# A change to a kernel

A Trainium2 kernel in raw Bass. Each change is traced through the code before it is run; then its result is given, and at the end why.

## The inputs

From the reference program:

~~~python
kernel_name = 'mk_seq_preln_d1_jaxref_r8_15c86d'
~~~

The reference program's inputs, by name, type and shape:

~~~text
L0_attn_x: float32 [32, 256, 128]
L0_attn_W_hg: float32 [384, 128]
L0_attn_b_hg: float32 [384]
L0_attn_W_out: float32 [128, 192]
L0_attn_b_out: float32 [128]
L0_attn_h0: float32 [192]
L0_ffn_ln1_g: float32 [128]
L0_ffn_ln1_b: float32 [128]
L0_ffn_ln2_g: float32 [128]
L0_ffn_ln2_b: float32 [128]
L0_ffn_Wq: float32 [128, 128]
L0_ffn_Wk: float32 [128, 128]
L0_ffn_Wv: float32 [128, 128]
L0_ffn_Wo: float32 [128, 128]
L0_ffn_Wg: float32 [128, 8]
L0_ffn_W1: float32 [8, 128, 512]
L0_ffn_b1: float32 [8, 512]
L0_ffn_W2: float32 [8, 512, 128]
L0_ffn_b2: float32 [8, 128]
~~~

## The kernel

This version passes the check below. Parts that the changes do not touch are left out, as marked.

~~~python
from contextlib import ExitStack
import numpy as np
import concourse.bass as bass
from concourse import mybir
ALU = mybir.AluOpType
ACT = mybir.ActivationFunctionType
AX = mybir.AxisListType
F32 = mybir.dt.float32
F16 = mybir.dt.float16
I32 = mybir.dt.int32
U32 = mybir.dt.uint32
P = 128
D = 128
NB, SL = 32, 256
T = NB * SL
NT = T // P
NG = NT // 4
NO = NT // 8
DI = 192
HC = DI // 2
HK = 64
NCH = DI // HK
H, DH = 16, 8
NE, F = 8, 512
FC = F // P
BS = 256
SEQ0 = [0, 12, 24, NB]
NP = len(SEQ0) - 1
# ... lines 29 to 33 left out
NBLK = BLK0[-1]
HN = TILE0[1]
TAB0 = [0, 2 * SEQ0[1] * SL // BS - (NE - 1)] + BLK0[2:]
NTAB = max(t1 - t0 for t0, t1 in zip(TAB0, TAB0[1:]))
NCLEAR = -(-NBLK * BS // 512)
EPS = 1e-5
MUL = 32.0
BIG = 3.0e38
C_ID = 0
C_TRI = C_ID + P
C_KEY = C_TRI + P
C_END = C_KEY + NE
def constants():
    c = np.zeros((P, C_END), np.float32)
    c[:, C_ID:C_ID + P] = np.eye(P)
    c[:, C_TRI:C_TRI + P] = np.triu(np.ones((P, P)), 1)
    c[:, C_KEY:C_KEY + NE] = NE - np.arange(NE)
    blocks = np.arange(NBLK, dtype=np.float32)[None]
    edge = np.zeros((4, 4, 2, SL), np.float16)
    edge[:, :, 1, :] = MUL
    return c, edge.reshape(4, -1), blocks
def layer_kernel(nc, x, w_hg, b_hg, w_out, b_out, h0, g1, be1, g2, be2, wq, wk, wv, wo, wg, w1, b1,
                 w2, b2, const, const_sel, const_blk, out):
    x_tok = x.rearrange("b (m p) d -> p (b m) d", p=P)
    out_tok = out.rearrange("b (m p) d -> p (b m) d", p=P)
    xs = nc.dram_tensor("expert_in", (NBLK * BS, 2 * D), F16, kind="Internal").ap()
    ys = nc.dram_tensor("expert_out", (NBLK * BS, D), F32, kind="Internal").ap()
    hl_dram = nc.dram_tensor("qk_parts", (NB, P, 4, SL), F16, kind="Internal").ap()
    ctx = ExitStack()
    with ctx:
        def sb(name, shape, dt=F32):
            return ctx.enter_context(nc.sbuf_tensor(name, shape, dt))
        def sem(name):
            return ctx.enter_context(nc.semaphore(name))
        bank = [ctx.enter_context(nc.psum_tensor(f"bank{k}", [P, 512], F32)) for k in range(8)]
# ... lines 69 to 72 left out
        X = sb("X", [P, NT, D])
        HT = sb("HT", [P, T])
        HTS = HT[:, :].bitcast(F16).rearrange("p (c t) -> p c t", c=2)
        MH = HT[:, :].rearrange("p (n d) -> p n d", d=D)
        V32 = MH
        MHL = HT[:, :].bitcast(F16).rearrange("p (n d) -> p n d", d=2 * D)
        Z = sb("Z", [P, NT, D])
# ... lines 80 to 101 left out
        QK = [sb(f"QK{s}", [P, 4, 2, SL], F16) for s in range(4)]
        VA = [sb(f"VA{s}", [P, 16, 64]) for s in range(2)]
        arena = sb("arena", [P, 8640])
        at = [0]
        def view(n, dt=F32):
            words = n if dt == F32 else n // 2
            v = arena[:, at[0]:at[0] + words]
            at[0] += words
            assert at[0] <= 8640
            return v if dt == F32 else v.bitcast(dt)
        at[0] = 6976
        whg = view(2 * 2 * DI, F16).rearrange("p (a c) -> p a c", a=2)
# ... lines 114 to 118 left out
        def gate_view(k, s):
            return zflat[:, (3 * k + s) * 512:(3 * k + s + 1) * 512]
        zg, ag, sh, gv = ([gate_view(k, s) for s in range(3)] for k in range(4))
        whg_in = zflat[:, 6144:6144 + 2 * DI]
# ... lines 123 to 131 left out
        PT = [view(512) for _ in range(8)]
        CT = view(512).rearrange("p (a t) -> p a t", a=2)
# ... lines 134 to 136 left out
        CN = view(2 * D).rearrange("p (t d) -> p t d", t=2)
        CNT = view(SL)
# ... lines 139 to 141 left out
        MT = view(512)
        lgs = [view((t1 - t0) * NE) for t0, t1 in zip(TILE0, TILE0[1:])]
        key, oh1, oh2, l2, cum = (view(HN * NE) for _ in range(5))
        by_token = [view(HN) for _ in range(9)]
# ... lines 146 to 158 left out
        XT = [wst[q // 2][:, BS * (q % 2):BS * (q % 2) + BS].bitcast(F16).rearrange("p (c t) -> p c t", c=2)
# ... lines 160 to 162 left out
        GH, GL = ([QK[s][:, 2 * k:2 * k + 2, :, :].rearrange("p a b t -> p (a b t)") for s in range(4)]
                  for k in range(2))
        YB = [view(2 * D).rearrange("p (h d) -> p h d", h=2) for _ in range(2)]
# ... lines 166 to 238 left out
        wo_done = sem("wo_done")
        x3_ready = sem("x3_ready")
        wst_in = [sem(f"wst_in{k}") for k in range(2)]
        wsplit = sem("wsplit")
# ... lines 243 to 250 left out
        lg_read = sem("lg_read")
        cnt_read = sem("cnt_read")
        xh5a = sem("xh5a")
        xh5d = sem("xh5d")
        tp5 = sem("tp5")
        mt_ready = sem("mt_ready")
        mh_ready = sem("mh_ready")
        base_ready = sem("base_ready")
        lg_done = sem("lg_done")
        tot_ready = sem("tot_ready")
        cnt_sum = sem("cnt_sum")
        dif_ready = sem("dif_ready")
        exp6 = sem("exp6")
        idx_ready = sem("idx_ready")
        tab_ready = sem("tab_ready")
        route_done = sem("route_done")
        scattered = [sem(f"scattered{k}") for k in range(NP)]
        xt_in = [sem(f"xt_in{k}") for k in range(4)]
        x7_ready = sem("x7_ready")
        hi5_ready = sem("hi5_ready")
        b1_done = sem("b1_done")
        b1_added = sem("b1_added")
        w1_own = sem("w1_own")
        id_ready = sem("id_ready")
        up_done = sem("up_done")
        gelu_done = sem("gelu_done")
        gl_ready = sem("gl_ready")
        down_done = sem("down_done")
        yb_ready = sem("yb_ready")
        yb_out = [sem(f"yb_out{k}") for k in range(2)]
        gat_in = [sem(f"gat_in{k}") for k in range(1 + NG - GRP0[1])]
        comb = sem("comb")
        o_out = [sem(f"o_out{k}") for k in range(2)]
        den_ready = sem("den_ready")
        gh_own = sem("gh_own")
        gh_act = sem("gh_act")
        cmb_own = sem("cmb_own")
        NPAR = 24
        ROUTE = [q + 4 for q in SEQ0[1:]]
        ROUTE0 = ROUTE[0]
        LAST = NO - 1
        def stats_at(b):
            return (b - 5) // 4 if b >= 5 and (b - 5) % 4 == 0 and (b - 5) // 4 < LAST else None
        def group_at(b):
            j, g = divmod(b, 4)
            return 2 * j + g if b >= 0 and g < 2 and j < LAST else None
        LEAD = 26
        def flat(ap):
            return ap.rearrange("p a d -> p (a d)")
        def tiles(buf, i):
            return buf[:, 4 * i:4 * i + 4, :]
        def octet(buf, j):
            return buf[:, 8 * j:8 * j + 8, :]
        def used(eng, sem_, n):
            if not isinstance(n, int) or n >= 1:
                eng.wait_ge(sem_, n)
        def part_of(tile):
            return sum(tile >= t for t in TILE0[1:-1])
        def blocks(eng, first, body, next_part=None, begin=1):
            begin = TAB0[1] // 4 - 1 if next_part else begin
            for b in range(first, 4 * begin):
                if next_part and b == TAB0[1] - 7:
                    next_part(1)
                body(b, b % 4)
            end = NBLK // 4 - 2
            cuts = [(TAB0[2] - 7) // 4] if next_part else []
            for p, (r0, r1) in enumerate(zip([begin] + cuts, cuts + [end])):
                if p:
                    next_part(2)
                with eng.Fori(r0, r1) as r:
                    for q in range(4):
                        body(4 * r + q, q)
            for b in range(4 * end, NBLK):
                body(b, b % 4)
        def exists(b):
            return not isinstance(b, int) or 0 <= b < NBLK
        block = ctx.enter_context(nc.Block())
        @block.sync
        def _(sp):
            def load_x(j):
                sp.dma_start(octet(X, j), x_tok[:, 8 * j:8 * j + 8, :]).then_inc(x_in[j], 16)
            def par(dst, src):
                sp.dma_start(dst, src, allow_slow_non_contiguous=True).then_inc(params_in, 16)
            def per_channel(h, col, src):
                for c, lo, hi, u, at_ in ((0, 0, 64, 0, 0), (1, 64, 96, 0, 0), (1, 0, 32, 1, 32), (2, 32, 96, 1, 0)):
                    par(col[64 * h + at_:64 * h + at_ + hi - lo, :, c:c + 1], src[lo:hi, u::2])
            def more(dst, src):
                sp.dma_start(dst, src).then_inc(more_in, 16)
# ... lines 339 to 374 left out
            def load_qk(n):
                k = n // 2
                sp.wait_ge(hl_out[k % 2], 16 * (k // 2 + 1))
                if n >= 4:
                    sp.wait_ge(st_done, 16 * (n - 4) + 16)
                else:
                    sp.wait_ge(edge_in, 64)
                for r, (q, k) in enumerate(((0, 2), (1, 2), (0, 3))):
                    sp.dma_start(QK[n % 4][r::4, :, :, :], hl_dram[n, :, q:k + 1:k - q, :]
                                 .rearrange("(m g) c t -> m g c t", g=4)).then_inc(qk_in[n % 4], 16)
# ... lines 385 to 391 left out
            def load_max(n):
                sp.wait_ge(nmt_ready, n + 1)
                sp.dma_start(QK[n % 4][31::32, :, 0, :], nmt[n % 2])\
                  .then_inc(nmt_in[n % 4], 16)
            def load_weight(k):
                if k >= 2:
                    sp.wait_ge(wsplit, 2 * (k - 1))
                e = k % NE
                if k < NE:
                    sp.dma_start(wst[k % 2][:, :], w1[e]).then_inc(wst_in[k % 2], 16)
                else:
                    sp.dma_start(wst[k % 2][:, :].rearrange("p (c f) -> p c f", c=FC),
                                 w2[e].rearrange("(c f) d -> f c d", f=P)).then_inc(wst_in[k % 2], 16)
# ... lines 405 to 413 left out
            def store_block(b, s):
                sp.wait_ge(yb_ready, b + 1)
                sp.dma_start(ys[bass.ds(b * BS, BS), :].rearrange("(h p) d -> p h d", p=P), YB[s])\
                  .then_inc(yb_out[s], 16)
            def load_block(b, q):
                sp.dma_start_transpose(XT[q], xs[bass.ds(b * BS, BS), :]).then_inc(xt_in[q], 16)
            def blocks_io(b, q):
                if exists(b + 7):
                    sp.wait_ge(up_done, b + 4)
                    load_block(b + 7, (q + 3) % 4)
                store_block(b, q % 2)
# ... lines 425 to 437 left out
        def _(pool):
            nc.gpsimd.memset(mhalf[:, :, :], -0.5).then_inc(preset, 1)
            def power(j, ready, done, n):
                pool.wait_ge(ready, j + 1)
                nc.gpsimd.tensor_tensor(rr[j % 2][:, 0:n, :], vv[j % 2][:, 0:n, :], mhalf[:, 0:n, :], ALU.pow)\
                    .then_inc(done, 1)
            def scaled(dst, src, j, n, t):
                return nc.gpsimd.tensor_scalar(dst, src, rr[j % 2][:, n, t:t + 1], nmr[j % 2][:, n, t:t + 1],
                                               ALU.mult, ALU.add)
            def power1(j):
                if j >= 2:
                    pool.wait_ge(xh1a, j - 1)
                    pool.wait_ge(xh1p, j - 1)
                power(j, norm1, rs1, 1)
            def normed1(j):
                pool.wait_ge(nmr1, j + 1)
                if j >= 2:
                    pool.wait_ge(tp1, j - 1)
                for t in range(4, 8):
                    last = scaled(xh[j % 2][:, t, :], X[:, 8 * j + t, :], j, 0, t)
                last.then_inc(xh1p, 1)
# ... lines 459 to 511 left out
            def power3(j):
                if j >= 2:
                    pool.wait_ge(z_act, 2 * j - 2)
                    pool.wait_ge(z_pool, 2 * j - 2)
                power(j, norm3, rs3, 2)
            def normed3(i):
                j = i // 2
                pool.wait_ge(nmr3, j + 1)
                if i >= 4:
                    pool.wait_ge(tp3, i - 3)
                for t in range(4):
                    k = 4 * (i % 2) + t
                    last = scaled(xh[j % 2][:, k, :], X[:, 4 * i + t, :], j, 1, k)
                last.then_inc(xh3, 1)
            def zed(i):
                j, k = i // 2, 4 * (i % 2) + 3
                scaled(Z[:, 4 * i + 3, :], X[:, 4 * i + 3, :], j, 0, k).then_inc(z_pool, 1)
# ... lines 529 to 541 left out
            def expand(b):
                pool.wait_ge(v3_ready, b // 2 + 1)
                if b >= 2:
                    pool.wait_ge(pv_done, 4 * (b - 2) + 4)
                src = V32[:, 2 * b:2 * b + 2, :].rearrange("p k (h e d) -> p (k h) e d", e=2, d=DH)
                dst = VA[b % 2][:, :, :].rearrange("p a c -> p (a c)")
                for gg in range(2):
                    last = nc.gpsimd.tensor_copy(
                        VA[b % 2][:, :, 48 * gg:48 * gg + DH], src[:, :, gg, :])
                    last.then_inc(va_ready, 1)
# ... lines 552 to 569 left out
            def small5(op, *args):
                op(*args).then_inc(ln5_own, 1)
            def moments5(j):
                T_, S_ = nc.gpsimd.tensor_tensor, nc.gpsimd.tensor_scalar
# ... lines 574 to 579 left out
                pool.wait_ge(ln5_own, 7 * j + 3)
                small5(S_, mean[0][:, :], ssum[:, :], 0.5, 0.0, ALU.mult, ALU.add)
                small5(T_, sq[:, :], sdif[:, :], sdif[:, :], ALU.mult)
                pool.wait_ge(ln5_own, 7 * j + 5)
                small5(S_, sq[:, :], sq[:, :], D / 4.0, 0.0, ALU.mult, ALU.add)
                pool.wait_ge(ln5_own, 7 * j + 6)
                small5(T_, sq[:, :], sm2[:, :], sq[:, :], ALU.add)
                pool.wait_ge(ln5_own, 7 * j + 7)
                S_(vv[0][:, 0, :], sq[:, :], 1.0 / D, EPS, ALU.mult, ALU.add).then_inc(norm5, 1)
                pool.wait_ge(norm5, j + 1)
                T_(rr[0][:, 0, :], vv[0][:, 0, :], mhalf[:, 0, :], ALU.pow).then_inc(rs5, 1)
            def normed5(j, g):
                pool.wait_ge(rs5, j + 1)
                if j >= 2:
                    pool.wait_ge(tp5, 2 * j - 2)
                    pool.wait_ge(mh_ready, j - 1)
                for t in range(4 * g, 4 * g + 4):
                    last = nc.gpsimd.tensor_scalar(xh[j % 2][:, t, :], Z[:, 8 * j + t, :], mean[0][:, t:t + 1],
                                                   rr[0][:, 0, t:t + 1], ALU.subtract, ALU.mult)
                last.then_inc(xh5, 1)
            def hi5(j):
                pool.wait_ge(va_ready, 2 * (4 * j + 4))
                pool.wait_ge(xh5, 2 * j + 2)
                nc.gpsimd.tensor_copy(octet(MHL, j)[:, :, 0:D], xh[j % 2][:, :, :]).then_inc(hi5_ready, 1)
            def lo5(j):
                pool.wait_ge(hi5_ready, j + 1)
                nc.gpsimd.tensor_tensor(octet(MHL, j)[:, :, D:2 * D], xh[j % 2][:, :, :], octet(MHL, j)[:, :, 0:D],
                                        ALU.subtract).then_inc(mh_ready, 1)
            def base(j):
                nc.gpsimd.tensor_tensor(octet(X, j), octet(X, j), octet(Z, j), ALU.add).then_inc(base_ready, 1)
            def scatter(n, k):
                pool.indirect_dma_start(xs, bass.IndirectOffsetOnAxis(idx[:, k, n:n + 1], 0),
                                        MHL[:, n, :], None).then_inc(scattered[part_of(n)], 16)
            def scatter_step(i):
                return 16 * (ROUTE0 + 4) + i * 12 // 5
            sent = [0]
            def scatter_due(before):
                i = sent[0]
                if i < 2 * HN and scatter_step(i) < before:
                    if i == 0:
                        pool.wait_ge(mh_ready, OCT0[1])
                        pool.wait_ge(idx_ready, 1)
                    pool.wait_ge(st_done, min(scatter_step(i), 16 * NB - 1) + 1)
                    scatter(i // 2, i % 2)
                    sent[0] += 1
                    return True
                return False
            for b in range(2, NB + 1):
                if b < NB:
                    expand(b)
                if b - 2 < 2 * NE:
                    split_weight(b - 2)
                j, phase = divmod(b - 6, 4)
                due = 16 * b + 5
                if 0 <= j < LAST and phase == 0:
                    moments5(j)
                    scatter_due(due)
                    normed5(j, 0)
                    scatter_due(due)
                    normed5(j, 1)
                if 0 <= j < LAST and phase == 1:
                    hi5(j)
                    scatter_due(due)
                    lo5(j)
                if 0 <= j < LAST and phase == 2:
                    base(j)
                while scatter_due(due):
                    pass
            while scatter_due(32 * NB):
# ... lines 649 to 662 left out
            pool.wait_ge(base_ready, NO)
            for p in range(NP):
                pool.wait_ge(scattered[p], 32 * (TILE0[p + 1] - TILE0[p]))
            for part in range(NP):
                for s in range(2):
                    pool.wait_ge(yb_out[s], 16 * ((BLK0[part + 1] + 1 - s) // 2))
# ... lines 669 to 675 left out
        def _(act):
            def copy(dst, src):
                return nc.scalar.activation(dst, src, ACT.Copy)
            def normed1(j):
                act.wait_ge(nmr1, j + 1)
                if j >= 2:
                    act.wait_ge(tp1, j - 1)
                for t in range(4):
                    last = nc.scalar.activation(xh[j % 2][:, t, :], X[:, 8 * j + t, :], ACT.Identity,
                                                bias=nmr[j % 2][:, 0, t:t + 1], scale=rr[j % 2][:, 0, t:t + 1])
                last.then_inc(xh1a, 1)
            def hi1(j):
                act.wait_ge(tp1, j + 1)
                for h in range(2):
                    last = copy(HTS[:, 0, 1024 * j + 512 * h:1024 * j + 512 * h + 512], bank[4 + 2 * (j % 2) + h][:, :])
                last.then_inc(xt_hi, 1)
# ... lines 692 to 706 left out
            def gates(u):
                s, c, k = u % 3, u % NCH, u % 2
                H_, G_ = bank[2 * k][:, :], bank[2 * k + 1][:, :]
                if u >= 3:
                    act.wait_ge(scan_done, 2 * (u - 2))
                act.wait_ge(hg_done, 2 * u + 1)
                nc.scalar.activation(sh[s], H_, ACT.Sigmoid, bias=bhg[:, 0, c:c + 1]).then_inc(sig_h, 1)
                act.wait_ge(hg_done, 2 * u + 2)
                nc.scalar.activation(zg[s], G_, ACT.Sigmoid, bias=bhg[:, 1, c:c + 1])
                nc.scalar.activation(ag[s], G_, ACT.Sigmoid, bias=bh2[:, 1, c:c + 1], scale=-1.0).then_inc(sig_g, 1)
            for u in range(NCH * NO):
                gates(u)
            def zed(i):
                j = i // 2
                act.wait_ge(nmr3, j + 1)
                for t in range(3):
                    k = 4 * (i % 2) + t
                    last = nc.scalar.activation(Z[:, 4 * i + t, :], X[:, 4 * i + t, :], ACT.Identity,
                                                bias=nmr[j % 2][:, 0, k:k + 1], scale=rr[j % 2][:, 0, k:k + 1])
                last.then_inc(z_act, 1)
            def hi3(i):
                act.wait_ge(tp3, i + 1)
                if i >= 2:
                    act.wait_ge(qkv_done, i - 1)
                copy(htg[i % 2][:, 0, :], bank[6 + i % 2][:, :]).then_inc(ht_hi, 1)
            def parts3(i):
                s = i % 2
                act.wait_ge(qkv_done, i + 1)
                if i >= 2:
                    act.wait_ge(hl_out[s], 16 * (i // 2))
                for c in range(2):
                    last = nc.scalar.activation(hl[s][:, :, 2 * c, :],
                                                bank[3 * s + c][:, :].rearrange("p (b t) -> p b t", b=2),
                                                ACT.Identity, bias=bqkv[:, c:c + 1])
                last.then_inc(hi_ready, 1)
                copy(V32[:, 4 * i:4 * i + 4, :], bank[3 * s + 2][:, :].rearrange("p (n d) -> p n d", d=D))\
                    .then_inc(v3_ready, 1)
# ... lines 744 to 750 left out
            def exp_step(t):
                act.wait_ge(st_done, t + 1)
                if t >= 8:
                    act.wait_ge(pv_done, t // 4 - 1)
                nc.scalar.activation(PT[t % 8], bank[3 + t % 2][:, :], ACT.Exp, scale=DH ** -0.5)\
                    .then_inc(exp_done, 1)
            def max_evac(n):
                act.wait_ge(nmt_done, n + 1)
                if n >= 2:
                    act.wait_ge(nmt_in[(n - 2) % 4], 16 * ((n - 2) // 4 + 1))
                nc.scalar.activation(nmt[n % 2], bank[7][0:H, 0:SL], ACT.Copy, scale=1.0 / MUL)\
                    .then_inc(nmt_ready, 1)
            def ctx_evac(b):
                act.wait_ge(pv_done, 4 * b + 4)
                if b:
                    act.wait_ge(ctt_done, b)
                copy(CT, bank[5][:, :].rearrange("p (a t) -> p a t", a=2)).then_inc(ct_ready, 1)
            def cnt_evac(b):
                act.wait_ge(cnt_done, b + 1)
                nc.scalar.activation(CNT, bank[6][:, 0:SL], ACT.Identity, bias=bqkv[:, 2:3]).then_inc(cnt_ready, 1)
            def mt_evac(k):
                act.wait_ge(tp5, k + 1)
                if k:
                    act.wait_ge(lg_done, k)
                nc.scalar.activation(MT, bank[6][:, :], ACT.Identity, bias=aff[:, 3:4], scale=aff[:, 2:3])\
                    .then_inc(mt_ready, 1)
            def exp_gate(part):
                act.wait_ge(dif_ready, part + 1)
                n = TILE0[part + 1] - TILE0[part]
                nc.scalar.activation(w_2[:, 0:n], dif[:, 0:n], ACT.Exp).then_inc(exp6, 1)
            for s in range(2):
                act.wait_ge(hl_out[s], 16 * NG // 2)
            max_evac(0)
            for b in range(NB + 1):
                for c in range(16):
                    if b < NB:
                        exp_step(16 * b + c)
                    if c == 0 and group_at(b - 7) is not None:
                        mt_evac(group_at(b - 7))
                    for part in range(NP - 1):
                        if c == 2 and b == ROUTE[part] + 2:
                            exp_gate(part)
                    if b > 0 and c == 3:
                        ctx_evac(b - 1)
                    if b + 1 < NB and c == 9:
                        max_evac(b + 1)
                    if b > 0 and c == 10:
                        cnt_evac(b - 1)
            act.wait_ge(tab_ready, 1)
            def gelu(b, q):
                s = q % 2
                e = act.value_load(blke[0:1, bass.ds(b, 1)], min_val=0, max_val=NE - 1)
                act.wait_ge(up_done, b + 1)
                used(act, gl_ready, b - 1)
                for c in range(FC):
                    last = nc.scalar.activation(G32[s][:, BS * c:BS * c + BS],
                                                bank[2 + 2 * s + c // 2][:, BS * (c % 2):BS * (c % 2) + BS],
                                                ACT.Gelu_apprx_tanh, bias=b1s[:, bass.ds(e * FC + c, 1)])
                last.then_inc(gelu_done, 1)
                used(act, down_done, b - 3)
                act.wait_ge(gelu_done, b + 1)
                copy(GH[q][:, 0:2 * BS], G32[s][:, 0:2 * BS]).then_inc(gh_act, 1)
            def experts(b, q):
                if exists(b + 2):
                    gelu(b + 2, (q + 2) % 4)
            def normed_last():
                act.wait_ge(nmr5, 1)
                act.wait_ge(tp5, 2 * LAST - 2)
                act.wait_ge(mh_ready, LAST - 1)
                for t in range(4):
                    last = nc.scalar.activation(xh[LAST % 2][:, t, :], Z[:, 8 * LAST + t, :], ACT.Identity,
                                                bias=nmr[1][:, 0, t:t + 1], scale=rr[1][:, 0, t:t + 1])
                last.then_inc(xh5a, 1)
            def mt_last():
                for g in range(2):
                    act.wait_ge(tp5, 2 * LAST + g + 1)
                    nc.scalar.activation(MT_last[g], bank[g][:, :], ACT.Identity, bias=aff[:, 3:4],
                                         scale=aff[:, 2:3]).then_inc(mt_ready, 1)
            def hi_last():
                act.wait_ge(xh5a, 1)
                act.wait_ge(xh5d, 1)
                copy(octet(MHL, LAST)[:, :, 0:D], xh[LAST % 2][:, :, :]).then_inc(hi5_ready, 1)
# ... lines 833 to 839 left out
            blocks(act, 2, experts, next_part=lambda p: act.wait_ge(tab_ready, p + 1))
            exp_gate(NP - 1)
        @block.vector
        def _(dve):
            V = nc.vector
            count = [0]
            def own(ins):
                ins.then_inc(dve_own, 1)
                count[0] += 1
            def settled():
                dve.wait_ge(dve_own, count[0])
            def stats(j, buf):
                for t in range(8):
                    last = V.bn_stats(mom[:, t, :], buf[:, 8 * j + t, :])
                own(last)
                settled()
# ... lines 856 to 869 left out
            def offsets(j, rs, done, n=1):
                s = j % 2
                dve.wait_ge(rs, j + 1)
                for r in range(n):
                    last = V.scalar_tensor_tensor(nmr[s][:, r, :], mean[s][:, :], -1.0, rr[s][:, r, :],
                                                  ALU.mult, ALU.mult)
                last.then_inc(done, 1)
            def moments1(j):
                dve.wait_ge(x_in[j], 16)
                stats(j, X)
                moments(j, norm1)
            def lo1(j):
                dve.wait_ge(xt_hi, j + 1)
                for h in range(2):
                    t = slice(1024 * j + 512 * h, 1024 * j + 512 * h + 512)
                    last = V.scalar_tensor_tensor(HTS[:, 1, t], HTS[:, 0, t], -1.0, bank[4 + 2 * (j % 2) + h][:, :],
                                                  ALU.mult, ALU.add)
                last.then_inc(xt_lo, 1)
# ... lines 888 to 905 left out
            def values(u):
                s, c = u % 3, u % NCH
                dve.wait_ge(sig_h, u + 1)
                V.scalar_tensor_tensor(gv[s], bank[2 * (u % 2)][:, :], bh2[:, 0, c:c + 1], sh[s], ALU.add, ALU.max)\
                    .then_inc(g_ready, 1)
            def product(u):
                s = u % 3
                dve.wait_ge(g_ready, u + 1)
                dve.wait_ge(sig_g, u + 1)
                V.tensor_tensor(zg[s], zg[s], gv[s], ALU.mult).then_inc(v_ready, 1)
            def scans(u):
                s, c, j = u % 3, u % NCH, u // NCH
                dve.wait_ge(v_ready, u + 1)
                if c == 0 and j >= 2:
                    dve.wait_ge(y_done, j - 1)
                for b in range(2):
                    t = slice(SL * b, SL * b + SL)
                    V.tensor_tensor_scan(ot[j % 2][:, c, t], ag[s][:, t], zg[s][:, t], h0g[:, c:c + 1],
                                         ALU.mult, ALU.add).then_inc(scan_done, 1)
            def add_y(j):
                dve.wait_ge(y_done, j + 1)
                for h in range(2):
                    x = tiles(X, 2 * j + h)
                    V.tensor_tensor(x, bank[6 - 2 * (j % 2) + h][:, :].rearrange("p (n d) -> p n d", d=D),
                                    x, ALU.add).then_inc(x1_ready, 1)
            def moments3(j):
                dve.wait_ge(x1_ready, 2 * j + 2)
                stats(j, X)
                moments(j, norm3, True)
# ... lines 935 to 949 left out
            def lo3(i):
                dve.wait_ge(ht_hi, i + 1)
                V.scalar_tensor_tensor(htg[i % 2][:, 1, :], htg[i % 2][:, 0, :], -1.0, bank[6 + i % 2][:, :],
                                       ALU.mult, ALU.add).then_inc(ht_lo, 1)
            def parts3(i):
                s = i % 2
                dve.wait_ge(hi_ready, i + 1)
                for c in range(2):
                    last = V.scalar_tensor_tensor(hl[s][:, :, 2 * c + 1, :],
                                                  bank[3 * s + c][:, :].rearrange("p (b t) -> p b t", b=2),
                                                  bqkv[:, c:c + 1], hl[s][:, :, 2 * c, :], ALU.add, ALU.subtract)
                last.then_inc(lo_ready, 1)
# ... lines 962 to 977 left out
            def max_chunk(u):
                n, g, j = u // 16, u // 4 % 4, u % 4
                dve.wait_ge(s_done, u + 1)
                if u % 16 == 0 and n >= 2:
                    dve.wait_ge(nmt_done, n - 1)
                V.tensor_reduce(nmax[n % 2][:, :, 4 * j + g],
                                bank[u % 3][:, :].rearrange("p (q t) -> p q t", q=2),
                                AX.X, ALU.max, negate=True).then_inc(max_done, 1)
            def b1_add(k):
                dve.wait_ge(b1_done, k + 1)
                dve.wait_ge(more_in, 48)
                V.tensor_tensor(b1s[:, FC * k:FC * k + FC], b1s[:, FC * k:FC * k + FC],
                                bank[7][:, 256 + FC * k:256 + FC * k + FC], ALU.add).then_inc(b1_added, 1)
            def ctx_norm(b):
                dve.wait_ge(ctt_done, b + 1)
                src = bank[6][:, :].rearrange("p (t h r) -> p t h r", t=2, r=16)
                V.reciprocal(rden, src[:, :, :, DH]).then_inc(den_ready, 1)
                dve.wait_ge(den_ready, b + 1)
                if b:
                    dve.wait_ge(cnt_done, b)
                V.tensor_tensor(CN.rearrange("p t (h d) -> p t h d", d=DH), src[:, :, :, 0:DH],
                                rden[:, :, :, None].broadcast_to([P, 2, H, DH]), ALU.mult).then_inc(cn_ready, 1)
            def ctx_add(b):
                dve.wait_ge(wo_done, b + 1)
                z2 = Z[:, 2 * b:2 * b + 2, :]
                V.tensor_tensor(z2, bank[7][:, 0:2 * D].rearrange("p (n d) -> p n d", d=D), z2, ALU.add)\
                    .then_inc(x3_ready, 1)
            def stat5(j, t):
                if t == 0:
                    dve.wait_ge(x3_ready, 4 * j + 4)
                    if j:
                        dve.wait_ge(norm5, j)
                last = V.bn_stats(mom[:, t, :], Z[:, 8 * j + t, :])
                if t == 7:
                    last.then_inc(st5, 1)
            def read_logits(k):
                dve.wait_ge(lg_done, k + 1)
                part = part_of(4 * k)
                g = k - GRP0[part]
                V.tensor_copy(lgs[part][:, 4 * NE * g:4 * NE * g + 4 * NE], bank[7][:, 288:288 + 4 * NE])\
                    .then_inc(lg_read, 1)
            def step(ins):
                own(ins)
                settled()
            def by_tile(v):
                return v.rearrange("p (n e) -> p n e", e=NE)
            def by_expert(v):
                return v.rearrange("p (e n) -> p e n", e=NE)
            def route(part):
                nt, nb = TILE0[part + 1] - TILE0[part], TAB0[part + 1] - TAB0[part]
# ... lines 1028 to 1032 left out
                of_blocks = slice(TAB0[part], TAB0[part + 1])
                sums = bank[1][:, 0:2 * NE] if part == NP - 1 else bank[7][:, 320:320 + 2 * NE]
                def over_e(v):
                    return v[:, :, None].broadcast_to([P, nt, NE])
                keys = cst[:, None, C_KEY:C_KEY + NE].broadcast_to([P, nt, NE])
                if part < NP - 1:
                    dve.wait_ge(lg_read, GRP0[part + 1])
                dve.wait_ge(ones_ready, 1)
# ... lines 1041 to 1065 left out
                dve.wait_ge(cnt_sum, part + 1)
                V.tensor_copy(cnts, sums).then_inc(cnt_read, 1)
                dve.wait_ge(cnt_read, part + 1)
                yield
                number, before = cnts[:, 0:NE], cnts[:, NE:2 * NE]
# ... lines 1071 to 1092 left out
                yield
                start = (0.0, endb[:, 2 * NE - 1:2 * NE], float(BLK0[NP - 1]))[part]
                step(V.tensor_tensor_scan(ends, ones[:, 0:ns], nblk[:, 0:ns], start, ALU.mult, ALU.add))
                yield
# ... lines 1097 to 1106 left out
                yield
                if part < NP - 1:
                    if part == 0:
                        step(V.tensor_scalar(rows, ends, float(BS), None, ALU.mult))
# ... lines 1111 to 1145 left out
                yield
                if part == 1:
                    step(V.tensor_copy(blki[:, 0:nb], blkf[:, 0:nb]))
                    yield
                    V.tensor_scalar(blke[:, of_blocks], blki[:, 0:nb], NE - 1, None, ALU.bitwise_and)\
                        .then_inc(tab_ready, 1)
                else:
                    V.tensor_scalar(blke[:, of_blocks], blkf[:, 0:nb], float(NE - 1), None, ALU.min)\
                        .then_inc(tab_ready, 1)
                yield
                dve.wait_ge(exp6, part + 1)
                step(V.tensor_scalar(w_1, w_2, 1.0, None, ALU.add))
                yield
                step(V.reciprocal(wts[:, 0, of_tiles], w_1))
                yield
                V.tensor_tensor(wts[:, 1, of_tiles], w_2, wts[:, 0, of_tiles], ALU.mult).then_inc(route_done, 1)
                for done in (idx_ready, tab_ready, route_done):
                    dve.wait_ge(done, part + 1)
                yield
            routes = [route(part) for part in range(NP - 1)]
            for u in range(LEAD):
                max_chunk(u)
            for b in range(NB + 1):
                for c in range(16):
                    if 16 * b + c + LEAD < 16 * NB:
                        max_chunk(16 * b + c + LEAD)
                    if stats_at(b) is not None and c < 8:
                        stat5(stats_at(b), c)
                    if c == 5 and 2 <= b < 2 + NE:
                        if group_at(b - 7) is not None:
                            dve.wait_ge(lg_done, group_at(b - 7) + 1)
                        b1_add(b - 2)
                    if c == 6 and group_at(b - 7) is not None:
                        read_logits(group_at(b - 7))
                    for r0, rest in zip(ROUTE, routes):
                        if 16 * r0 + 6 <= 16 * b + c < 16 * r0 + 22 or 16 * r0 + 37 <= 16 * b + c < 16 * r0 + 78:
                            next(rest, None)
                            if 16 * b + c + LEAD >= 16 * NB:
                                next(rest, None)
                    if b == NB and c < 6:
                        if c == 0:
                            dve.wait_ge(x3_ready, NB - 1)
                            dve.wait_ge(norm5, LAST)
                        V.bn_stats(mom[:, c, :], Z[:, 8 * LAST + c, :])
                    if b > 0 and c == 6:
                        ctx_norm(b - 1)
                    if b > 0 and c == 13:
                        ctx_add(b - 1)
            for rest in routes:
                for _ in rest:
                    pass
            def split(b, q):
                dve.wait_ge(gelu_done, b + 1)
                used(dve, down_done, b - 3)
                V.tensor_copy(GH[q][:, 2 * BS:], G32[q % 2][:, 2 * BS:]).then_inc(gh_own, 1)
                dve.wait_ge(gh_act, b + 1)
                dve.wait_ge(gh_own, b + 1)
                V.tensor_tensor(GL[q], G32[q % 2], GH[q], ALU.subtract).then_inc(gl_ready, 1)
            def y_out(b, s):
                e = dve.value_load(blke[0:1, bass.ds(b, 1)], min_val=0, max_val=NE - 1)
                dve.wait_ge(down_done, b + 1)
                used(dve, yb_out[s], 8 * (b - s))
                parts = bank[6 + s][:, :].rearrange("p (h k d) -> p h k d", h=2, k=2)
                bias = b2b[:, bass.ds(e, 1), :].broadcast_to([P, 2, D])
                V.tensor_tensor(YB[s], parts[:, :, 1, :], bias, ALU.add).then_inc(y_own, 1)
                dve.wait_ge(y_own, b + 1)
                V.tensor_tensor(YB[s], parts[:, :, 0, :], YB[s], ALU.add).then_inc(yb_ready, 1)
            def experts(b, q):
                if exists(b - 1):
                    y_out(b - 1, (q + 1) % 2)
                if exists(b + 2):
                    split(b + 2, (q + 2) % 4)
            def offsets_last():
                s = LAST % 2
                dve.wait_ge(rs_last, 1)
                V.scalar_tensor_tensor(nmr[s][:, 0, :], mean[s][:, :], -1.0, rr[s][:, 0, :], ALU.mult, ALU.mult)\
                    .then_inc(nmr5, 1)
                dve.wait_ge(tp5, 2 * LAST - 2)
                dve.wait_ge(mh_ready, LAST - 1)
                for t in range(4, 8):
                    last = V.tensor_scalar(xh[s][:, t, :], Z[:, 8 * LAST + t, :], mean[s][:, t:t + 1],
                                           rr[s][:, 0, t:t + 1], ALU.subtract, ALU.mult)
                last.then_inc(xh5d, 1)
            def logits_last():
                dve.wait_ge(lg_done, 2 * NO)
                step(V.tensor_copy(lgs[NP - 1][:, -8 * NE:], bank[0][:, 0:8 * NE]))
                dve.wait_ge(lg_read, 2 * LAST)
            dve.wait_ge(x3_ready, NB)
            for t in range(6, 8):
                last = V.bn_stats(mom[:, t, :], Z[:, 8 * LAST + t, :])
            own(last)
            settled()
            moments(LAST, norm_last)
            rest = route(NP - 1)
            for b in range(-2, 16):
                experts(b, b % 4)
# ... lines 1242 to 1245 left out
                for _ in range({1: 2, 5: 5, 6: 0}.get(b, 3) if 1 <= b < 13 else 0):
                    next(rest)
            blocks(dve, 16, experts, begin=4)
            y_out(NBLK - 1, (NBLK - 1) % 2)
            for _ in rest:
                pass
            dve.wait_ge(base_ready, NO)
# ... lines 1253 to 1272 left out
        def _(pe):
            def mm(dst, lhsT, rhs, start=True, stop=True):
                return nc.tensor.matmul(dst, lhsT, rhs, start=start, stop=stop)
            def transposes(bk, src, t0):
                for t in range(4):
                    last = nc.tensor.transpose(bk[:, P * t:P * t + P], src[:, t0 + t, :], ident)
                return last
            pe.wait_ge(const_in, 16)
            for j in range(NO):
# ... lines 1282 to 1334 left out
            def tp3_step(i):
                pe.wait_ge(xh3, i + 1)
                if i >= 2:
                    pe.wait_ge(ht_lo, i - 1)
                transposes(bank[6 + i % 2], xh[i // 2 % 2], 4 * (i % 2)).then_inc(tp3, 1)
# ... lines 1340 to 1364 left out
            def st_half(t, kt):
                n, g, j = t // 16, t // 4 % 4, t % 4
                k = QK[n % 4][32 * j:32 * j + 32, g, :, :]
                return mm(bank[3 + t % 2][:, SL * kt:SL * kt + SL], k[:, 1, P * kt:P * kt + P], k[:, 0, :])
            def s_half(u, qt):
                n, g, j = u // 16, u // 4 % 4, u % 4
                k = QK[n % 4][32 * j:32 * j + 31, g, :, :]
                return mm(bank[u % 3][:, SL * qt:SL * qt + SL], k[:, 0, P * qt:P * qt + P], k[:, 1, :])
            def st_waits(t):
                if t % 16 == 0:
                    n = t // 16
                    pe.wait_ge(nmt_in[n % 4], 16 * (n // 4 + 1))
                if t >= 2:
                    pe.wait_ge(exp_done, t - 1)
            def s_waits(u):
                if u % 16 == 0:
                    n = u // 16
                    pe.wait_ge(qk_in[n % 4], 48 * (n // 4 + 1))
                if u >= 3:
                    pe.wait_ge(max_done, u - 2)
# ... lines 1385 to 1398 left out
            def pv(G):
                b, g = G // 4, G % 4
                gp, gg = g // 2, g % 2
                pe.wait_ge(exp_done, 4 * G + 4)
                if g == 0:
                    pe.wait_ge(va_ready, 2 * b + 2)
                    if b:
                        pe.wait_ge(ct_ready, b)
                for kt in range(2):
                    for j in range(4):
                        c = 64 * (8 * kt + 4 * gp + j) + 32 * gg
                        last = mm(bank[5][32 * j:32 * j + 32, SL * gp:SL * gp + SL],
                                  VA[b % 2][:, 8 * kt + 4 * gp + j, 32 * gg:32 * gg + 32],
                                  PT[(4 * G + j) % 8][:, SL * kt:SL * kt + SL],
                                  start=gg == 0 and kt == 0, stop=gg == 1 and kt == 1)
                last.then_inc(pv_done, 1)
            def max_t(n):
                pe.wait_ge(max_done, 16 * n + 16)
                if n > 0:
                    pe.wait_ge(nmt_ready, n)
                    pe.wait_ge(x3_ready, max(n - 2, 0))
                for qt in range(2):
                    last = mm(bank[7][0:H, P * qt:P * qt + P], nmax[n % 2][:, qt, :], ident)
                last.then_inc(nmt_done, 1)
            def b1_shift(k, half):
                if half == 0:
                    pe.wait_ge(wst_in[k % 2], 16 * (k // 2 + 1))
                    pe.wait_ge(x3_ready, k + 1)
                for c in range(FC // 2 * half, FC // 2 * half + FC // 2):
                    last = mm(bank[7][:, 256 + FC * k + c:256 + FC * k + c + 1], wst[k % 2][:, P * c:P * c + P],
                              aff[:, 3:4])
                if half == 1:
                    last.then_inc(b1_done, 1)
            def ctx_t(b):
                pe.wait_ge(ct_ready, b + 1)
                if b:
                    pe.wait_ge(cnt_ready, b)
                for qt in range(2):
                    for gp in range(2):
                        last = nc.tensor.transpose(bank[6][:, SL * qt + P * gp:SL * qt + P * gp + P],
                                                   CT[:, gp, P * qt:P * qt + P], ident)
                last.then_inc(ctt_done, 1)
            def ctx_n(b):
                pe.wait_ge(cn_ready, b + 1)
                for qt in range(2):
                    last = nc.tensor.transpose(bank[6][:, P * qt:P * qt + P], CN[:, qt, :], ident)
                last.then_inc(cnt_done, 1)
            def ctx_o(b, more):
                pe.wait_ge(cnt_ready, b + 1)
                if more:
                    pe.wait_ge(nmt_ready, b + 3)
                for qt in range(2):
                    last = mm(bank[7][:, P * qt:P * qt + P], CNT[:, P * qt:P * qt + P], wos[:, :])
                last.then_inc(wo_done, 1)
            def tp5_group(k):
                j, g = divmod(k, 2)
                pe.wait_ge(xh5, k + 1)
                transposes(bank[6], xh[j % 2], 4 * g).then_inc(tp5, 1)
            def logits(k, dst, mt, tiles=range(4)):
                if tiles[0] == 0:
                    pe.wait_ge(mt_ready, k + 1)
                for t in tiles:
                    last = mm(dst[:, NE * t:NE * t + NE], mt[:, P * t:P * t + P], wgs[:, :])
                if tiles[-1] == 3:
                    last.then_inc(lg_done, 1)
            def counts(part, dst):
                pe.wait_ge(tot_ready, part + 1)
                mm(dst[:, 0:NE], ones[:, 0:P], tot)
                mm(dst[:, NE:2 * NE], cst[:, C_TRI:C_TRI + P], tot).then_inc(cnt_sum, 1)
# ... lines 1468 to 1475 left out
            def expert_of(b):
                return pe.value_load(blke[0:1, bass.ds(b, 1)], min_val=0, max_val=NE - 1)
            def up_part(w, e, c):
                return w[:, bass.ds(e, 1), P * c:P * c + P].rearrange("p a f -> p (a f)")
            def up(b, q, e):
                for c in range(FC):
                    dst = bank[2 + 2 * (q % 2) + c // 2][:, BS * (c % 2):BS * (c % 2) + BS]
                    mm(dst, up_part(w1h, e, c), XT[q][:, 0, :], stop=False)
                    yield
                    mm(dst, up_part(w1h, e, c), XT[q][:, 1, :], start=False, stop=False)
                    yield
                    last = mm(dst, up_part(w1l, e, c), XT[q][:, 0, :], start=False)
                    if c < FC - 1:
                        yield
                last.then_inc(up_done, 1)
                yield
            def down(b, q, e):
                for h in range(2):
                    dst = bank[6 + q % 2][:, 2 * P * h:2 * P * h + 2 * P]
                    for c in range(FC):
# ... lines 1496 to 1500 left out
                        last = mm(dst[:, 0:P], GL[q][:, x], w, start=False, stop=c == FC - 1)
                        if h == 0 or c < FC - 1:
                            yield
                last.then_inc(down_done, 1)
                yield
            known = {}
            def experts(b):
                q, u, qu = b % 4, b + 3, (b + 3) % 4
                for x in (u, b):
                    if exists(x) and x not in known:
                        known[x] = expert_of(x)
                ups, downs = [], []
                if exists(u):
                    pe.wait_ge(xt_in[qu], 4 * (u - qu) + 16)
                    used(pe, gelu_done, u - 1)
                    ups = up(u, qu, known[u])
                if exists(b):
                    pe.wait_ge(gl_ready, b + 1)
                    used(pe, yb_ready, b - 1)
                    downs = down(b, q, known.pop(b))
                for turn in range(12):
                    for _ in zip(range(1), ups):
                        pass
                    for _ in zip(range(1 + turn % 2), downs):
                        pass
                    if turn == 4 and exists(b + 4):
                        if b + 4 in TAB0:
                            pe.wait_ge(tab_ready, TAB0.index(b + 4) + 1)
                        known[b + 4] = expert_of(b + 4)
            for t in range(16 * NB + 16):
                b, c = t // 16, t % 16
                if b < NB:
                    scores(t, t + LEAD, True, t + LEAD < 16 * NB)
                if c % 4 == 2 and 6 <= t < 16 * NB + 6:
                    pv((t - 6) // 4)
                if c < 2 and 2 <= b < 2 + NE:
                    b1_shift(b - 2, c)
                if c in (3, 4) and group_at(b - 7) is not None:
                    pe.wait_ge(x3_ready, b - 1)
                    pe.wait_ge(lg_read, group_at(b - 7))
                    logits(group_at(b - 7), bank[7][:, 288:288 + 4 * NE], MT, range(2 * c - 6, 2 * c - 4))
                for part in range(NP - 1):
                    if c == 3 and b == ROUTE[part] + 2:
                        pe.wait_ge(x3_ready, b - 1)
                        counts(part, bank[7][:, 320:320 + 2 * NE])
                if b > 0 and c == 5:
                    if group_at(b - 7) is not None:
                        pe.wait_ge(mt_ready, group_at(b - 7) + 1)
                    ctx_t(b - 1)
                if b + 1 < NB and c == 8:
                    if 2 <= b < 2 + NE:
                        pe.wait_ge(b1_added, b - 1)
                    if group_at(b - 7) is not None:
                        pe.wait_ge(lg_read, group_at(b - 7) + 1)
                    if b - 2 in ROUTE:
                        pe.wait_ge(cnt_read, ROUTE.index(b - 2) + 1)
                    max_t(b + 1)
                if b > 0 and c == 9:
                    ctx_n(b - 1)
                if b > 0 and c == 12:
                    ctx_o(b - 1, b + 1 < NB)
                if c == 13 and group_at(b - 6) is not None:
                    tp5_group(group_at(b - 6))
                if b == NB and c == 6:
                    pe.wait_ge(tab_ready, 1)
                    pe.wait_ge(max_done, 16 * NB)
                    pe.wait_ge(wsplit, 4 * NE)
                    experts(-3)
                if b == NB and c == 10:
                    experts(-2)
            pe.wait_ge(x3_ready, NB)
            experts(-1)
            experts(0)
            pe.wait_ge(xh5a, 1)
            transposes(bank[0], xh[LAST % 2], 0).then_inc(tp5, 1)
            pe.wait_ge(xh5d, 1)
            transposes(bank[1], xh[LAST % 2], 4).then_inc(tp5, 1)
            experts(1)
            pe.wait_ge(mt_ready, 2 * NO)
            for g in range(2):
                logits(2 * LAST + g, bank[0][:, 4 * NE * g:4 * NE * g + 4 * NE], MT_last[g])
            for b in range(2, NBLK):
                if b == 7:
                    counts(NP - 1, bank[1][:, 0:2 * NE])
                experts(b)
def kernel(**inputs):
    import concourse.bacc as bacc
    from concourse.bass_utils import run_bass_kernel_spmd
    a = {k: np.asarray(v) for k, v in inputs.items()}
    const, const_sel, const_blk = constants()
# ... lines 1591 to 1616 left out
    args = [nc.dram_tensor(k, v.shape, mybir.dt.from_np(v.dtype), kind="ExternalInput").ap()
            for k, v in arrays.items()]
    args.append(nc.dram_tensor("out", (NB, SL, D), F32, kind="ExternalOutput").ap())
    layer_kernel(nc, *args)
    return run_bass_kernel_spmd(nc, [arrays], core_ids=[0]).results[0]["out"]
~~~

## The check

Each version is built for the chip and then run in the instruction-level simulator with its race detector on. The run must end, and the outputs must be finite and agree with the reference within bounds. A version can fail by a data race, a semaphore race, a deadlock, NaN or inf, wrong values, a read of memory that it has not written, or a refusal by the build. The simulator fills memory that was never written with NaN and refuses most reads of bytes that still belong to an earlier tile.

## Change 1, to the kernel above

~~~diff
--- before.py
+++ after.py
@@ -287,7 +287,8 @@
         cmb_own = sem("cmb_own")
         NPAR = 24
         ROUTE = [q + 4 for q in SEQ0[1:]]
-        ROUTE0 = ROUTE[0]
+        COUNT = [ROUTE[0] + 4, ROUTE[1] + 2]
+        SEND0 = ROUTE[0] + 9
         LAST = NO - 1
         def stats_at(b):
             return (b - 5) // 4 if b >= 5 and (b - 5) % 4 == 0 and (b - 5) // 4 < LAST else None
@@ -611,7 +612,7 @@
                 pool.indirect_dma_start(xs, bass.IndirectOffsetOnAxis(idx[:, k, n:n + 1], 0),
                                         MHL[:, n, :], None).then_inc(scattered[part_of(n)], 16)
             def scatter_step(i):
-                return 16 * (ROUTE0 + 4) + i * 12 // 5
+                return 16 * SEND0 + 2 * i
             sent = [0]
             def scatter_due(before):
                 i = sent[0]
@@ -788,7 +789,7 @@
                     if c == 0 and group_at(b - 7) is not None:
                         mt_evac(group_at(b - 7))
                     for part in range(NP - 1):
-                        if c == 2 and b == ROUTE[part] + 2:
+                        if c == 2 and b == COUNT[part]:
                             exp_gate(part)
                     if b > 0 and c == 3:
                         ctx_evac(b - 1)
@@ -1177,7 +1178,11 @@
                         b1_add(b - 2)
                     if c == 6 and group_at(b - 7) is not None:
                         read_logits(group_at(b - 7))
-                    for r0, rest in zip(ROUTE, routes):
+                    if ROUTE[0] <= b < COUNT[0] and c in (1, 3, 10, 12):
+                        next(routes[0])
+                    if b == COUNT[0] and c in (6, 9, 11, 15) or b > COUNT[0] and c in (1, 3, 7, 9, 11, 15):
+                        next(routes[0], None)
+                    for r0, rest in zip(ROUTE[1:], routes[1:]):
                         if 16 * r0 + 6 <= 16 * b + c < 16 * r0 + 22 or 16 * r0 + 37 <= 16 * b + c < 16 * r0 + 78:
                             next(rest, None)
                             if 16 * b + c + LEAD >= 16 * NB:
@@ -1535,14 +1540,14 @@
                     pv((t - 6) // 4)
                 if c < 2 and 2 <= b < 2 + NE:
                     b1_shift(b - 2, c)
+                for part in range(NP - 1):
+                    if c == 3 and b == COUNT[part]:
+                        pe.wait_ge(x3_ready, b - 1)
+                        counts(part, bank[7][:, 320:320 + 2 * NE])
                 if c in (3, 4) and group_at(b - 7) is not None:
                     pe.wait_ge(x3_ready, b - 1)
                     pe.wait_ge(lg_read, group_at(b - 7))
                     logits(group_at(b - 7), bank[7][:, 288:288 + 4 * NE], MT, range(2 * c - 6, 2 * c - 4))
-                for part in range(NP - 1):
-                    if c == 3 and b == ROUTE[part] + 2:
-                        pe.wait_ge(x3_ready, b - 1)
-                        counts(part, bank[7][:, 320:320 + 2 * NE])
                 if b > 0 and c == 5:
                     if group_at(b - 7) is not None:
                         pe.wait_ge(mt_ready, group_at(b - 7) + 1)
@@ -1552,8 +1557,8 @@
                         pe.wait_ge(b1_added, b - 1)
                     if group_at(b - 7) is not None:
                         pe.wait_ge(lg_read, group_at(b - 7) + 1)
-                    if b - 2 in ROUTE:
-                        pe.wait_ge(cnt_read, ROUTE.index(b - 2) + 1)
+                    if b in COUNT:
+                        pe.wait_ge(cnt_read, COUNT.index(b) + 1)
                     max_t(b + 1)
                 if b > 0 and c == 9:
                     ctx_n(b - 1)
~~~

### Trace

1. The diff, hunk by hunk.
 - Constants: `ROUTE0` goes; `COUNT = [ROUTE[0] + 4, ROUTE[1] + 2]` and `SEND0 = ROUTE[0] + 9` arrive. With `SEQ0 = [0, 12, 24, 32]`, `ROUTE = [16, 28, 36]`, `COUNT = [20, 30]`, `SEND0 = 25`.
 - Pool: `scatter_step(i)` moves from `16 * 20 + i * 12 // 5` to `16 * 25 + 2 * i`. It touches the `st_done` wait values, `scattered`, `idx`, `MHL`, `xs`.
 - ScalarE: `exp_gate(part)` moves to `b == COUNT[part]`, c = 2. It touches `dif_ready`, `exp6`, `w_2`.
 - VectorE: part 0 of the routing gets its own stepping, at c in (1, 3, 10, 12) for b = 16..19, then from b = 20 on other c. Part 1 keeps its schedule.
 - TensorE: `counts` moves ahead of `logits` within a step and to `COUNT[part]`. It touches bank 7 columns 288 to 336, `tot_ready`, `cnt_sum`.
 - TensorE: the `cnt_read` wait before `max_t` follows `COUNT`.

2. The constants. Does a printed line still name `ROUTE0`? Its only printed use was in `scatter_step`, which is replaced. Left-out lines might use it, and nothing is concluded from them. `COUNT` has two entries and is indexed by `part` in `range(NP - 1)`, which is 0 and 1, so the index stays inside.

3. The scatter schedule. `HN` is 24 tiles for 12 sequences of two tiles, so i runs from 0 to 47. First: 400. Middle, i = 24: 448. Last, i = 47: 494. The wait is `min(scatter_step(i), 16 * NB - 1) + 1`, at most 495, and `st_done` reaches 512, so it can be met. The first scatter still waits with `pool.wait_ge(idx_ready, 1)` and `pool.wait_ge(mh_ready, OCT0[1])`, so data order rests on those and not on the step number. The pool holds no new wait that feeds the routing. This place closes on `pool.wait_ge(idx_ready, 1)`.

4. VectorE stepping of part 0: which instruction does the first `next(routes[0])` put on the queue? The condition `ROUTE[0] <= b < COUNT[0] and c in (1, 3, 10, 12)` is first true at b = 16, c = 1. The old condition `16 * r0 + 6 <= 16 * b + c` with r0 = 16 was first true at step 262, which is b = 16, c = 6. The start is therefore five steps earlier.
 The printed head of `route` contains `if part < NP - 1: dve.wait_ge(lg_read, GRP0[part + 1])`, then `dve.wait_ge(ones_ready, 1)`. This is the generator's entry, before any printed `yield`.

5. What is `GRP0[1]`? Its definition is left out. `read_logits` uses `part = part_of(4 * k)` and `g = k - GRP0[part]`, so `GRP0` counts four-tile groups before a part. `TAB0[1] = 2 * SEQ0[1] * SL // BS - (NE - 1)` and `ROUTE` put 12 sequences in part 0. `SL = 256` gives two tiles each, thus 24 tiles and six groups. The wait is for `lg_read >= 6`.

6. Who makes `lg_read` six, and when? The only printed increment is in `read_logits(k)`, one per group: `V.tensor_copy(lgs[part]...)` with `.then_inc(lg_read, 1)`. It is called at `c == 6 and group_at(b - 7) is not None`.
 `group_at(0)` = 0 at b = 7; `group_at(1)` = 1 at b = 8; b = 11 and 12 give 2 and 3; b = 15 gives `group_at(8)` = 4; b = 16 gives `group_at(9)`, where divmod is (2, 1), so 5.
 Before b = 16, c = 6 the vector queue has issued five reads, for groups 0 to 4. So `lg_read` can be at most 5 at b = 16, c = 1. The total agrees with `dve.wait_ge(lg_read, 2 * LAST)`, which expects 14 from groups 0 to 13.

7. Can the sixth increment come from behind the wait? Both the wait and `read_logits(5)` stand in `@block.vector`. The Trainium skill's PSUM page says that the VectorE queue is strict FIFO; its architecture page gives each engine one instruction stream of its own. The wait at b = 16, c = 1 holds the queue, and the copy that would raise `lg_read` from 5 to 6 lies five steps later in that same stream. No other engine increments `lg_read` in the printed code.

8. Could unseen lines move the wait past c = 6? Lines 1028 to 1032 of `route` are left out, between `nt, nb` and `of_blocks`; a `yield` there would postpone the wait by one call. Two calls fall before c = 6, at c = 1 and c = 3. Only two or more yields among those definitions would carry the wait to c = 10, and the printed lines show none. The old schedule fits this reading: it first called the generator at c = 6, directly after the `read_logits` line of the same iteration. For part 1, r0 = 28 starts at b = 28, c = 6, where `group_at(21)` = 11 makes the count 12, which is 48 tiles over four; that part is untouched.

9. What stops with VectorE? `max_chunk(16 * 16 + 1 + LEAD)` is issued before the wait at c = 1, but the later chunks are not. TensorE waits in `s_waits` on `max_done` at u - 2, so the score stream runs a few steps more and blocks. `st_done` then stops, and with it `exp_done` on ScalarE. TensorE may have finished `logits(5)`, but `lg_done` is not what the VectorE wait asks for. Nothing outside the vector queue releases it.

10. TensorE reorder, briefly. At b = 20, c = 3, `counts(0, bank[7][:, 320:336])` now precedes `logits(7)` in columns 288 to 320. Each matmul is its own single-step group, and the columns are disjoint. Does TensorE write bank 7 while VectorE copies the sums? At b = 20, c = 6 VectorE first runs `read_logits(7)`, which waits `lg_done >= 8`, so the logits have landed before that step's route call reads `sums`. TensorE touches bank 7 next at `max_t`, after `cnt_read`. The overlap would be closed by `dve.wait_ge(lg_done, k + 1)`, provided the 17th call reaches the copy; lines between are left out.

11. ScalarE and the later calls. Sixteen calls occur in b = 16..19, the same number as the old first window of 16. `exp_gate(0)` at b = 20, c = 2 waits `dif_ready >= 1`, whose producer is in left-out lines. After that, four calls at b = 20 and six per block would likely reach `idx_ready` in time.

12. Weighing. One fault stands out: VectorE waits for `lg_read >= 6` ahead of its own sixth increment, and it holds on every schedule, since both sit in one in-order queue. The scatter, gate and count moves show nothing that comes sooner. The forecast is that the run stalls around b = 16, with VectorE waiting on itself and the other engines behind it. The remaining doubt is in the unprinted definition of `GRP0` and the five left-out lines at the head of `route`.

Verdict before the run: it deadlocks (chance of passing: 5 in 100).

### Result

The version deadlocked.

~~~text
DeadlockException: Deadlock detected!
simulate(): machine quiescent with 15 timeline(s) still parked — deadlock:
  Core 0: DVE waits for an instruction of its own.
  The program has branches, so an instruction said to be still to come may never run.
  Core 0: DVE is stuck at I-7363 (EventSemaphore, just before kernel.py:1044): lg_read (Sem196) is 5 and must be >= 6. DVE I-7380 (TensorCopy, kernel.py:1018) would add 1, but comes 11 instructions after this wait, on the same engine; 8 more instructions would add to it.
  Core 0: PL is stuck at I-1270 (TensorCopy, kernel.py:550): pv_done (Sem177) is 64 and must be >= 68. PE I-13194 (Matmult, kernel.py:1280) would add 1, but comes 22 instructions after I-13166, where PE is stuck; 63 more instructions would add to it.
  Core 0: SP is stuck at I-356 (DMACopy, kernel.py:395): nmt_ready (Sem170) is 17 and must be >= 18. ACT I-3657 (Activa
~~~

## Trying a fix

Steps 6 and 7 found this fault: the message has DVE holding `lg_read` at 5 for 6, with its own adding TensorCopy 11 instructions later. Part 0 must first be stepped after `read_logits(5)`, yet keep four calls in each of blocks 16 to 19; part 1 starts correctly.

~~~diff
--- before.py
+++ after.py
@@ -1179,5 +1179,5 @@
                     if c == 6 and group_at(b - 7) is not None:
                         read_logits(group_at(b - 7))
-                    if ROUTE[0] <= b < COUNT[0] and c in (1, 3, 10, 12):
+                    if ROUTE[0] <= b < COUNT[0] and c in (7, 9, 10, 12):
                         next(routes[0])
                     if b == COUNT[0] and c in (6, 9, 11, 15) or b > COUNT[0] and c in (1, 3, 7, 9, 11, 15):
~~~

The first call now falls at b = 16, c = 7, after `read_logits(5)` at c = 6, so the sixth increment precedes the wait. Sixteen calls still precede `counts` at b = 20. A risk remains in left-out yields: the copy of the sums must come by c = 8, before `max_t` needs `cnt_read`, and only the 17th call lies there. The last part also makes sixteen calls before its `counts`, which supports that count. Chance of passing: 85 in 100.

The patched version passed the check.

The run confirms that the first call at b = 16, c = 7 lies behind `read_logits(5)`, and that sixteen calls before `counts` suffice in the simulator; the patched version was not run on a chip. The patch cures the fault. It gives up the calls at c = 1 and c = 3 in blocks 17 to 19 too, where only block 16 was at fault. The placing of the left-out yields was likely, not read.

## Why change 1 failed

The deciding rule, from the code and the Trainium skill's PSUM page, which makes VectorE's queue strict FIFO: an in-order queue cannot pass a wait when an increment that the wait still needs stands only later in that same queue.

The old window began at `16 * r0 + 6`, just after the `read_logits` call of that step, which protected the same wait. A chip would hang too (not run there). The parked Pool and Sync waits likely follow from it.

The trace in hindsight. Steps 6 and 7 decided it, and they hold. Step 5 inferred `GRP0[1]` from an unprinted definition; the run settles it at six. Step 8 left open that unseen yields might postpone the wait; the stall shows that none carried it past the sixth copy. Step 9's chain fits: chunks up to u = 283 give 284 counts, so `s_waits` would block u = 287, at t = 261, before `pv(64)` at t = 262, which agrees with `pv_done` at 64. That TensorE stands at that wait is likely, not printed. Steps 10 and 11 rested partly on left-out lines; the patched version's pass supports them in the simulator only.

To carry over. When a generator of instructions is started earlier on an engine, count its first wait against the increments already issued at the new starting step, above all where the same engine makes those increments later in its own queue.
